# A change to a kernel

A Trainium2 kernel in Tile for eight cores. Each change is traced through the code before it is run; then its result is given, and at the end why.

## The inputs

From the reference program:

~~~python
kernel_name = 'mk_decoder_postln_d1_seqx_r4_0f1b91'
~~~

The reference program's inputs, by name, type and shape, before any split over the cores:

~~~text
x: bfloat16 [16, 256, 512]
ctx_2048: bfloat16 [16, 256, 512]
L0_attn_Wq: bfloat16 [512, 2048]
L0_attn_bq: bfloat16 [2048]
L0_attn_Wk: bfloat16 [512, 512]
L0_attn_bk: bfloat16 [512]
L0_attn_Wv: bfloat16 [512, 512]
L0_attn_bv: bfloat16 [512]
L0_attn_Wo: bfloat16 [2048, 512]
L0_attn_bo: bfloat16 [512]
L0_xattn_w: bfloat16 [512]
L0_xattn_u: bfloat16 [512]
L0_ffn_W: bfloat16 [512, 512]
L0_ffn_bias: bfloat16 [512]
L0_ffn_rw1: bfloat16 [64, 512]
L0_ffn_rb1: bfloat16 [64]
L0_ffn_rw2: bfloat16 [32, 64]
L0_ffn_rb2: bfloat16 [32]
L0_ffn_A: bfloat16 [16, 16, 512]
L0_ffn_B: bfloat16 [16, 512, 16]
L0_ffn_gates: bfloat16 [16]
~~~

## The kernel

This version passes the check below.

~~~python
import numpy as np
import ml_dtypes
import concourse.bass as bass
from concourse import mybir
from concourse.kernels.custom_comms.mesh import tile_mesh_allgather_device
BF = mybir.dt.bfloat16
F = mybir.dt.float32
U32 = mybir.dt.uint32
A = mybir.ActivationFunctionType
OP = mybir.AluOpType
RG = [list(range(8))]
SH = ("core_a", "core_b", "hbm")
H, HKV, D, G = 16, 4, 128, 4
SCALE = 0.25
EPS = 1e-5
SAFE = 2.0 ** 60
def input_shard_spec():
    return {"x": (SH, None, None), "ctx_2048": (SH, None, None)}
def _consts():
    d = np.arange(128)
    eye = np.eye(128)
    rot = np.zeros((128, 128))
    rot[d[0::2], d[1::2]] = -1.0
    rot[d[1::2], d[0::2]] = 1.0
    theta = 1.0 / 10000.0 ** (np.arange(0, 128, 2, dtype=np.float64) / 128)
    ang = np.arange(256)[None, :] * np.repeat(theta, 2)[:, None]
    sgn = np.where(d % 2 == 0, -1.0, 1.0)[:, None]
    e0 = np.zeros((128, 128))
    e0[0, :] = 1.0
    iota = np.broadcast_to(np.repeat(np.arange(16), 16)[None, :], (128, 256))
    return np.concatenate([eye, rot.T, e0, np.cos(ang), np.sin(ang), sgn * np.sin(ang), iota],
                          axis=1).astype(ml_dtypes.bfloat16)
def kernel(tc, ins, outs):
    nc = tc.nc
    V, S, T, P, SY = nc.vector, nc.scalar, nc.tensor, nc.gpsimd, nc.sync
    with tc.sbuf_pool(name="cst", bufs=1) as cs, tc.sbuf_pool(name="wk", bufs=2) as wk, \
            tc.sbuf_pool(name="act", bufs=3) as ac, \
            tc.psum_pool(name="mm", bufs=3) as pm, tc.psum_pool(name="po", bufs=2) as po, \
            tc.psum_pool(name="tp", bufs=2) as tpp, tc.psum_pool(name="ch", bufs=1) as pch:
        S.preload_act_table_set("natural_log_exp_and_others")
        warm = cs.tile([128, 512], BF, name="warm")
        V.memset(warm[:], 0.0)
        csa = cs.tile([128, 384], BF, name="csa")
        csb = cs.tile([128, 1024], BF, name="csb")
        tabs = nc.inline_tensor(_consts(), name="tables")
        xT = cs.tile([128, 4, 512], BF, name="xT")
        SY.dma_start_transpose(out=xT[:], in_=ins["x"][:].flatten_outer_dims())
        wk_s = cs.tile([128, 4, 512], BF, tag="sA", name="wk_s")
        SY.dma_start(out=wk_s[:], in_=ins["L0_attn_Wk"][:].rearrange("(n p) c -> p n c", p=128))
        SY.dma_start(out=csa[:], in_=tabs[:, 0:384])
        vec = cs.tile([32, 128], BF, name="vec")
        P.memset(vec[:], 0.0)
        P.dma_start(out=vec[16:20, :], in_=ins["L0_attn_bk"][:].rearrange("(h d) -> h d", d=128))
        P.dma_start(out=vec[0:16, :], in_=ins["L0_attn_bq"][:].rearrange("(h d) -> h d", d=128))
        P.dma_start(out=vec[20:24, :], in_=ins["L0_xattn_w"][:].rearrange("(h d) -> h d", d=128))
        P.dma_start(out=vec[24:28, :], in_=ins["L0_xattn_u"][:].rearrange("(h d) -> h d", d=128))
        P.dma_start(out=vec[28:29, 0:64], in_=ins["L0_ffn_rb1"][:].unsqueeze(0))
        SY.dma_start(out=csb[:], in_=tabs[:, 384:1408])
        wv_s = cs.tile([128, 4, 512], BF, tag="sB", name="wv_s")
        SY.dma_start(out=wv_s[:], in_=ins["L0_attn_Wv"][:].rearrange("(n p) c -> p n c", p=128))
        rowb = cs.tile([128, 3, 512], BF, name="rowb")
        V.memset(rowb[:], 0.0)
        for i, n in enumerate(("L0_attn_bv", "L0_attn_bo", "L0_ffn_bias")):
            P.dma_start(out=rowb[0:1, i, :], in_=ins[n][:].unsqueeze(0))
        rw2 = cs.tile([32, 64], BF, name="rw2")
        P.dma_start(out=rw2[:], in_=ins["L0_ffn_rw2"][:])
        rg = cs.tile([128, 2, 16], BF, name="rg")
        P.dma_start(out=rg[64:65, 0, :], in_=ins["L0_ffn_rb2"][0:16].unsqueeze(0))
        P.dma_start(out=rg[64:65, 1, :], in_=ins["L0_ffn_gates"][:].unsqueeze(0))
        wq_s = cs.tile([128, 4, 4, 512], BF, tag="bA", name="wq_s")
        for g in range(4):
            SY.dma_start(out=wq_s[:, g], in_=ins["L0_attn_Wq"][:, g * 512:(g + 1) * 512].rearrange("(n p) c -> p n c", p=128))
        wo_s = cs.tile([128, 16, 512], BF, tag="bB", name="wo_s")
        xn = cs.tile([128, 4, 512], BF, name="xn")
        vT = cs.tile([128, 4, 512], BF, name="vT")
        wT = cs.tile([128, 4, 512], BF, name="wT")
        aT = cs.tile([128, 4, 256], BF, name="aT")
        r1T = cs.tile([128, 4, 64], BF, name="r1T")
        bsb = cs.tile([128, 16, 4, 16], BF, name="bsb")
        def wo_load(q):
            SY.dma_start(out=wo_s[:, q * 4:(q + 1) * 4, :], in_=ins["L0_attn_Wo"][q * 512:(q + 1) * 512, :].rearrange("(n p) c -> p n c", p=128))
        def late_loads(k):
            if k == 0:
                wo_load(1)
            elif k == 1:
                wo_load(2)
                wo_load(3)
            elif k == 2:
                SY.dma_start(out=xn[:], in_=ins["x"][:].flatten_outer_dims().rearrange("(n p) c -> p n c", p=128))
                SY.dma_start_transpose(out=vT[:], in_=ins["ctx_2048"][:].flatten_outer_dims())
            elif k == 3:
                SY.dma_start_transpose(out=wT[:], in_=ins["L0_ffn_W"][:])
                SY.dma_start_transpose(out=r1T[:], in_=ins["L0_ffn_rw1"][:])
            elif k == 4:
                SY.dma_start_transpose(out=aT[:], in_=ins["L0_ffn_A"][:].flatten_outer_dims())
                SY.dma_start(out=bsb[:], in_=ins["L0_ffn_B"][:].rearrange("e (p j) r -> p e j r", j=4))
        wo_load(0)
        eye, rotT, e0 = (csa[:, i * 128:(i + 1) * 128] for i in range(3))
        cosb, sinb, sgnb = (csb[:, 256 * i:256 * (i + 1)] for i in range(3))
        iota = csb[:, 768:1024]
        def rep(tab, n):
            return tab.unsqueeze(1).to_broadcast([128, n, 256])
        def mm(shape=(128, 512), dt=F):
            return pm.tile(list(shape), dt, tag="mm", name="mm")
        def ch(shape=(128, 512), dt=F):
            return pch.tile(list(shape), dt, tag="ch", name="ch")
        wp = mm()
        for i in range(10):
            T.matmul(wp[:], lhsT=warm[:, 0:128], rhs=warm[:], start=(i == 0), stop=(i == 9))
        epst = cs.tile([128, 1], F, name="epst")
        V.memset(epst[:], EPS)
        vp = tpp.tile([128, 32], BF, tag="tp", name="vp")
        T.transpose(vp[:], vec[:], eye[0:32, 0:32])
        vc = cs.tile([128, 32], F, name="vc")
        V.tensor_copy(out=vc[:], in_=vp[:])
        cn = cs.tile([128, 4], F, name="cn")
        V.tensor_tensor(out=cn[:], in0=vc[:, 20:24], in1=vc[:, 24:28], op=OP.add)
        V.tensor_scalar(out=cn[:], in0=cn[:], scalar1=-1.0, scalar2=None, op0=OP.mult)
        kr = cs.tile([128, 4, 512], BF, name="kr")
        kcs = {}
        def kproj(j):
            p = mm()
            for c in range(4):
                T.matmul(p[:], lhsT=wk_s[:, c, j * 128:(j + 1) * 128], rhs=xT[:, c, :], start=(c == 0), stop=(c == 3))
            kb = ac.tile([128, 2, 256], BF, tag="kb", name="kb", bufs=2)
            S.activation(out=kb[:], in_=p[:].rearrange("p (b t) -> p b t", b=2), func=A.Identity, bias=vc[:, 16 + j:17 + j])
            kc = ac.tile([128, 2, 256], BF, tag="kc", name="kc", bufs=3)
            ks = ac.tile([128, 2, 256], BF, tag="ks", name="ks", bufs=3)
            V.tensor_tensor(out=kc[:], in0=kb[:], in1=rep(cosb, 2), op=OP.mult)
            V.tensor_tensor(out=ks[:], in0=kb[:], in1=rep(sinb, 2), op=OP.mult)
            kcs[j] = kc, ks
        def krope(j):
            kc, ks = kcs[j]
            p1 = mm()
            T.matmul(p1[:], lhsT=eye, rhs=kc[:].rearrange("p b t -> p (b t)"), start=True, stop=False)
            T.matmul(p1[:], lhsT=rotT, rhs=ks[:].rearrange("p b t -> p (b t)"), start=False, stop=True)
            V.tensor_copy(out=kr[:, j, :], in_=p1[:])
        va = cs.tile([128, 4, 4, 130], BF, name="va")
        P.memset(va[:, :, :, 128:130], 1.0)
        def vproj(tt):
            p = mm()
            for c in range(4):
                T.matmul(p[:], lhsT=xT[:, c, tt * 128:(tt + 1) * 128], rhs=wv_s[:, c, :], start=(c == 0), stop=False)
            T.matmul(p[:], lhsT=e0, rhs=rowb[:, 0, :], start=False, stop=True)
            S.activation(out=va[:, tt, :, 0:128], in_=p[:].rearrange("p (j d) -> p j d", j=4), func=A.Copy)
        bp = cs.tile([128, 2, 128, 4], BF, name="bp")
        r2 = cs.tile([128, 16], BF, name="r2")
        hs = [cs.tile([128, 128], BF, name=f"hs{k}") for k in range(2)]
        def prep_ffn():
            for hf in range(2):
                tp = tpp.tile([128, 4, 128], BF, tag="tp", name="tpB")
                for o4 in range(4):
                    src = wk.tile([128, 128], BF, tag="bsrc", name="bsrc")
                    P.tensor_copy(out=src[:].rearrange("p (e r) -> p e r", r=16), in_=bsb[:, hf * 8:(hf + 1) * 8, o4, :])
                    T.transpose(tp[:, o4, :], src[:], eye)
                S.activation(out=bp[:, hf].rearrange("p a j -> p j a"), in_=tp[:], func=A.Copy)
            tp = tpp.tile([64, 32], BF, tag="tp", name="tpR")
            T.transpose(tp[:], rw2[:], eye[0:32, 0:32])
            P.memset(r2[64:128, :], 0.0)
            V.tensor_copy(out=r2[0:64, :], in_=tp[:, 0:16])
            V.tensor_tensor(out=r2[64:65, :], in0=rg[64:65, 0, :], in1=rg[64:65, 1, :], op=OP.add)
            for k in range(2):
                P.memset(hs[k][64:128, :], 0.0)
                P.memset(hs[k][64:65, :], 1.0)
        qr = [cs.tile([128, 4, 4, 256], BF, name=f"qr{b}") for b in range(2)]
        mark = {}
        def qproj(b, g):
            qb = ac.tile([128, 4, 256], BF, tag="qb", name="qb")
            qw = ac.tile([128, 4, 256], BF, tag="qw", name="qw")
            for jp in range(2):
                p = mm((128, 2, 256))
                for jj in range(2):
                    j = jp * 2 + jj
                    for c in range(4):
                        T.matmul(p[:, jj, :], lhsT=wq_s[:, g, c, j * 128:(j + 1) * 128], rhs=xT[:, c, b * 256:(b + 1) * 256],
                                 start=(c == 0), stop=(c == 3))
                    S.activation(out=qb[:, j, :], in_=p[:, jj, :], func=A.Identity, bias=vc[:, g * 4 + j:g * 4 + j + 1])
            SY.dma_start(out=qw[0:128:2], in_=qb[1:128:2])
            last = SY.dma_start(out=qw[1:128:2], in_=qb[0:128:2])
            with tc.issue_after(last.ins):
                late_loads(b * 4 + g)
            V.tensor_tensor(out=qr[b][:, g], in0=qb[:], in1=rep(cosb, 4), op=OP.mult)
            V.tensor_tensor(out=qw[:], in0=qw[:], in1=rep(sgnb, 4), op=OP.mult)
            mark[b, g] = V.tensor_tensor(out=qr[b][:, g], in0=qr[b][:, g], in1=qw[:], op=OP.add).ins
        on = [cs.tile([128, 4, 4, 128], BF, name=f"on{tt}") for tt in range(4)]
        rl = cs.tile([128, 2, 4, 2, 4], F, name="rl")
        def attn(b, g):
            P0 = ac.tile([128, 4, 256], BF, tag="P0", name="P0", bufs=2)
            P1 = ac.tile([128, 4, 128], BF, tag="P1", name="P1", bufs=2)
            q = qr[b][:, g]
            s0 = b * 256
            for jp in range(2):
                p = mm((128, 2, 256))
                for jj in range(2):
                    T.matmul(p[:, jj], lhsT=kr[:, jp * 2 + jj, s0:s0 + 128], rhs=q[:, jp * 2 + jj, :], start=True, stop=True)
                S.activation(out=P0[:, jp * 2:jp * 2 + 2, :], in_=p[:], func=A.Exp, scale=SCALE)
            P.affine_select(out=P0[:, :, 0:128], in_=P0[:, :, 0:128], pattern=[[0, 4], [1, 128]], compare_op=OP.is_ge, fill=0.0, base=0, channel_multiplier=-1)
            p = mm((128, 4, 128))
            for j in range(4):
                T.matmul(p[:, j], lhsT=kr[:, j, s0 + 128:s0 + 256], rhs=q[:, j, 128:256], start=True, stop=True)
            S.activation(out=P1[:], in_=p[:], func=A.Exp, scale=SCALE)
            P.affine_select(out=P1[:], in_=P1[:], pattern=[[0, 4], [1, 128]], compare_op=OP.is_ge, fill=0.0, base=0, channel_multiplier=-1)
            for th in range(2):
                for jp in range(2):
                    o = po.tile([128, 2, 256], F, tag="o", name="o")
                    for jj in range(2):
                        j = jp * 2 + jj
                        T.matmul(o[:, jj, 0:129], lhsT=P0[:, j, th * 128:(th + 1) * 128], rhs=va[:, b * 2, j, 0:129], start=True, stop=(th == 0))
                        if th == 1:
                            T.matmul(o[:, jj, 0:129], lhsT=P1[:, j, :], rhs=va[:, b * 2 + 1, j, 0:129], start=False, stop=True)
                    r = rl[:, b, g, th, jp * 2:jp * 2 + 2]
                    V.reciprocal(r, o[:, :, 128])
                    V.tensor_tensor(out=on[b * 2 + th][:, g, jp * 2:jp * 2 + 2, :], in0=o[:, :, 0:128],
                                    in1=r.unsqueeze(2).to_broadcast([128, 2, 128]), op=OP.mult)
        def slow_attn(b, g):
            q = qr[b][:, g]
            for th in range(2):
                tt, ns = b * 2 + th, th + 1
                ss = ac.tile([128, 4, 256], F, tag="ss", name="ss", bufs=1)
                for st in range(ns):
                    p = mm((128, 4, 128))
                    for j in range(4):
                        s0 = b * 256 + st * 128
                        T.matmul(p[:, j], lhsT=q[:, j, th * 128:(th + 1) * 128], rhs=kr[:, j, s0:s0 + 128], start=True, stop=True)
                    S.activation(out=ss[:, :, st * 128:(st + 1) * 128], in_=p[:], func=A.Copy, scale=SCALE)
                diag = ss[:, :, th * 128:(th + 1) * 128]
                P.affine_select(out=diag, in_=diag, pattern=[[0, 4], [-1, 128]], compare_op=OP.is_ge, fill=-1e30, base=0, channel_multiplier=1)
                mx = ac.tile([128, 4], F, tag="mx", name="mx", bufs=1)
                V.tensor_reduce(out=mx[:], in_=ss[:, :, 0:ns * 128], axis=mybir.AxisListType.X, op=OP.max)
                V.tensor_tensor(out=ss[:, :, 0:ns * 128], in0=ss[:, :, 0:ns * 128],
                                in1=mx[:].unsqueeze(2).to_broadcast([128, 4, ns * 128]), op=OP.subtract)
                pn = ac.tile([128, 4, 256], BF, tag="P0", name="pn", bufs=2)
                S.activation(out=pn[:, :, 0:ns * 128], in_=ss[:, :, 0:ns * 128], func=A.Exp)
                pt = ac.tile([128, 2, 4, 128], BF, tag="qb", name="pt")
                for st in range(ns):
                    tp = tpp.tile([128, 4, 128], BF, tag="tp", name="tps")
                    for j in range(4):
                        T.transpose(tp[:, j, :], pn[:, j, st * 128:(st + 1) * 128], eye)
                    V.tensor_copy(out=pt[:, st], in_=tp[:])
                for jp in range(2):
                    o = po.tile([128, 2, 256], F, tag="o", name="os")
                    for jj in range(2):
                        j = jp * 2 + jj
                        for st in range(ns):
                            T.matmul(o[:, jj, 0:129], lhsT=pt[:, st, j, :], rhs=va[:, b * 2 + st, j, 0:129], start=(st == 0), stop=(st == ns - 1))
                    r = ac.tile([128, 2], F, tag="rs", name="rs", bufs=1)
                    V.reciprocal(r[:], o[:, :, 128])
                    V.tensor_tensor(out=on[tt][:, g, jp * 2:jp * 2 + 2, :], in0=o[:, :, 0:128],
                                    in1=r[:].unsqueeze(2).to_broadcast([128, 2, 128]), op=OP.mult)
        def softmax_flag():
            flat = rl[:].rearrange("p a b c d -> p (a b c d)")
            ex = wk.tile([128, 2], F, tag="ex", name="ex")
            V.tensor_reduce(out=ex[:, 0:1], in_=flat, axis=mybir.AxisListType.X, op=OP.max)
            V.tensor_reduce(out=ex[:, 1:2], in_=flat, axis=mybir.AxisListType.X, op=OP.min)
            bad = wk.tile([128, 2], BF, tag="bad", name="bad")
            V.tensor_scalar(out=bad[:, 0:1], in0=ex[:, 0:1], scalar1=SAFE, scalar2=None, op0=OP.is_gt)
            V.tensor_scalar(out=bad[:, 1:2], in0=ex[:, 1:2], scalar1=1.0 / SAFE, scalar2=None, op0=OP.is_lt)
            pf = ch((1, 2))
            T.matmul(pf[:], lhsT=va[:, 0, 0, 128:129], rhs=bad[:], start=True, stop=True)
            fl = wk.tile([1, 1], F, tag="fl", name="fl")
            V.tensor_reduce(out=fl[:], in_=pf[:], axis=mybir.AxisListType.X, op=OP.add)
            fi = wk.tile([1, 1], mybir.dt.int32, tag="flag", name="flag")
            V.tensor_copy(out=fi[:], in_=fl[:])
            return nc.values_load(fi[0:1, 0:1], min_val=0, max_val=256)
        def ln(ps, out, fast=False):
            st = wk.tile([128, 6], F, tag="st", name="st")
            mv = wk.tile([128, 2], F, tag="mv", name="mv")
            V.bn_stats(out=st[:], in_=ps)
            V.bn_aggr(out=mv[:], in_=st[:])
            lv = wk.tile([128, 1], F, tag="lv", name="lv")
            S.activation(out=lv[:], in_=mv[:, 1:2], func=A.Ln, bias=epst[:])
            rs = wk.tile([128, 1], F, tag="rs", name="rs")
            S.activation(out=rs[:], in_=lv[:], func=A.Exp, scale=-0.5)
            if fast:
                V.tensor_scalar(out=out, in0=ps, scalar1=mv[:, 0:1], scalar2=rs[:], op0=OP.subtract, op1=OP.mult)
            else:
                nm = wk.tile([128, 1], F, tag="nm", name="nm")
                V.scalar_tensor_tensor(out=nm[:], in0=mv[:, 0:1], scalar=-1.0, in1=rs[:], op0=OP.mult, op1=OP.mult)
                S.activation(out=out, in_=ps, func=A.Identity, scale=rs[:], bias=nm[:])
        x1a = cs.tile([128, 4, 512], BF, tag="sA", name="x1a")
        x1 = [x1a[:, tt, :] for tt in range(4)]
        x1Ta = cs.tile([128, 4, 4, 128], BF, name="x1Ta")
        x1T = [x1Ta[:, tt] for tt in range(4)]
        def attn_out(tt):
            oT = wk.tile([128, 16, 128], BF, tag="oT", name="oT")
            p = mm()
            T.matmul(p[:], lhsT=eye, rhs=xn[:, tt, :], start=True, stop=False)
            T.matmul(p[:], lhsT=e0, rhs=rowb[:, 1, :], start=False, stop=False)
            for q in range(2):
                tp = tpp.tile([128, 8, 128], BF, tag="tp", name="tpo")
                for i in range(8):
                    h = q * 8 + i
                    T.transpose(tp[:, i, :], on[tt][:, h // 4, h % 4, :], eye)
                if q == 0 and tt == 3:
                    V.tensor_copy(out=oT[:, 0:8, :], in_=tp[:])
                else:
                    S.activation(out=oT[:, q * 8:q * 8 + 8, :], in_=tp[:], func=A.Copy)
            for h in range(16):
                T.matmul(p[:], lhsT=oT[:, h, :], rhs=wo_s[:, h, :], start=False, stop=(h == 15))
            ln(p[:], x1[tt][:], fast=(tt == 3))
            tp = tpp.tile([128, 4, 128], BF, tag="tp", name="tpx")
            for c in range(4):
                T.transpose(tp[:, c, :], x1[tt][:, c * 128:(c + 1) * 128], eye)
            if tt < 2:
                S.activation(out=x1T[tt][:], in_=tp[:], func=A.Copy)
            else:
                V.tensor_copy(out=x1T[tt][:], in_=tp[:])
        prev = {}
        x2a = cs.tile([128, 4, 512], BF, tag="sB", name="x2a")
        x2 = [x2a[:, tt, :] for tt in range(4)]
        x2T = [cs.tile([128, 4, 128], BF, name=f"x2T_{tt}") for tt in range(4)]
        def wkv(tt):
            b, th = tt // 2, tt % 2
            o_ = wk.tile([128, 4, 129], F, tag="ob", name="ob")
            p_ = wk.tile([128, 4, 129], BF, tag="pb", name="pb")
            q_ = wk.tile([128, 4, 129], BF, tag="qbs", name="qbs")
            a2 = wk.tile([128, 4, 129], F, tag="a2", name="a2")
            e2 = wk.tile([128, 4, 129], BF, tag="e2", name="e2")
            ev = wk.tile([128, 4, 129], BF, tag="ev", name="ev")
            P.memset(a2[:, :, 0:1], 0.0)
            for t_, init, pv in zip((o_, ev, e2), (-1e38, 0.0, 0.0), prev.get(b, (None,) * 3)):
                if th == 0:
                    P.memset(t_[:, :, 0:1], init)
                else:
                    P.tensor_copy(out=t_[:, :, 0:1], in_=pv[:, :, 128:129])
            prev[b] = (o_, p_, q_)
            k = x1T[tt]
            v = vT[:, :, tt * 128:(tt + 1) * 128]
            dl = wk.tile([128, 4, 128], F, tag="dl", name="dl")
            gg = wk.tile([128, 4, 128], F, tag="gg", name="gg")
            ff = wk.tile([128, 4, 128], BF, tag="ff", name="ff")
            t1 = wk.tile([128, 4, 128], BF, tag="t1", name="t1")
            t2 = wk.tile([128, 4, 128], BF, tag="t2", name="t2")
            lt = wk.tile([128, 4, 128], F, tag="lt", name="lt")
            rc = wk.tile([128, 4, 128], BF, tag="rc", name="rc")
            y = wk.tile([128, 4, 128], BF, tag="y", name="y")
            nh = 2
            VP = P if tt < 2 else V
            w_ = 4 // nh
            for hh in range(nh):
                cc = slice(hh * w_, (hh + 1) * w_)
                for c in range(hh * w_, (hh + 1) * w_):
                    V.tensor_tensor_scan(out=o_[:, c, 1:129], data0=k[:, c, :], data1=vc[:, 20 + c:21 + c].to_broadcast([128, 128]),
                                         initial=o_[:, c, 0:1], op0=OP.max, op1=OP.add)
                VP.tensor_tensor(out=dl[:, cc], in0=k[:, cc], in1=o_[:, cc, 0:128], op=OP.subtract)
                S.activation(out=a2[:, cc, 1:129], in_=dl[:, cc], func=A.Exp, scale=-1.0)
                VP.tensor_scalar(out=gg[:, cc], in0=dl[:, cc], scalar1=0.0, scalar2=None, op0=OP.min)
                S.activation(out=e2[:, cc, 1:129], in_=gg[:, cc], func=A.Exp)
                for c in range(hh * w_, (hh + 1) * w_):
                    S.activation(out=ff[:, c, :], in_=dl[:, c, :], func=A.Exp, scale=-1.0, bias=cn[:, c:c + 1])
            for hh in range(nh):
                cc = slice(hh * w_, (hh + 1) * w_)
                def flat(t_):
                    return t_[:, cc].rearrange("p c t -> p (c t)")
                V.tensor_scalar(out=a2[:, cc, 1:129], in0=a2[:, cc, 1:129], scalar1=1.0, scalar2=None, op0=OP.min)
                V.tensor_tensor_scan(out=flat(q_), data0=flat(a2), data1=flat(e2), initial=0.0, op0=OP.mult, op1=OP.add)
                VP.tensor_scalar(out=ff[:, cc], in0=ff[:, cc], scalar1=1e13, scalar2=None, op0=OP.min)
                V.tensor_tensor(out=t2[:, cc], in0=ff[:, cc], in1=q_[:, cc, 0:128], op=OP.mult)
                S.activation(out=lt[:, cc], in_=t2[:, cc], func=A.Ln, bias=1.0)
                S.activation(out=rc[:, cc], in_=lt[:, cc], func=A.Exp, scale=-1.0)
                VP.tensor_tensor(out=ev[:, cc, 1:129], in0=e2[:, cc, 1:129], in1=v[:, cc], op=OP.mult)
                V.tensor_tensor_scan(out=flat(p_), data0=flat(a2), data1=flat(ev), initial=0.0, op0=OP.mult, op1=OP.add)
                V.tensor_tensor(out=t1[:, cc], in0=ff[:, cc], in1=p_[:, cc, 0:128], op=OP.mult)
                VP.tensor_tensor(out=t1[:, cc], in0=t1[:, cc], in1=v[:, cc], op=OP.add)
            for hh in range(nh):
                cc = slice(hh * w_, (hh + 1) * w_)
                V.tensor_tensor(out=y[:, cc], in0=t1[:, cc], in1=rc[:, cc], op=OP.mult)
            p = ch() if tt < 2 else mm()
            T.matmul(p[:], lhsT=eye, rhs=x1[tt][:], start=True, stop=False)
            for c in range(4):
                T.matmul(p[:, c * 128:(c + 1) * 128], lhsT=y[:, c, :], rhs=eye, start=False, stop=(c == 3))
            ln(p[:], x2[tt][:], fast=(tt == 3))
            tp = tpp.tile([128, 4, 128], BF, tag="tp", name="tpy")
            for c in range(4):
                T.transpose(tp[:, c, :], x2[tt][:, c * 128:(c + 1) * 128], eye)
            if tt < 3:
                S.activation(out=x2T[tt][:], in_=tp[:], func=A.Copy)
            else:
                V.tensor_copy(out=x2T[tt][:], in_=tp[:])
        o_dram = outs[0][:].rearrange("(r b) (h q) c -> b h q r c", b=2, h=2)
        evs = [None]
        def ffn(tt):
            xk = x2T[tt]
            mc = ch if tt < 2 else mm
            ph = mc((64, 128))
            for c in range(4):
                T.matmul(ph[:], lhsT=r1T[:, c, :], rhs=xk[:, c, :], start=(c == 0), stop=(c == 3))
            hb = wk.tile([64, 128], F, tag="hb", name="hb")
            hm = wk.tile([64, 128], F, tag="hm", name="hm")
            V.tensor_scalar(out=hm[:], in0=ph[:], scalar1=vc[0:64, 28:29], scalar2=-40.0, op0=OP.add, op1=OP.max)
            V.tensor_scalar(out=hb[:], in0=ph[:], scalar1=vc[0:64, 28:29], scalar2=None, op0=OP.add)
            S.activation(out=hm[:], in_=hm[:], func=A.Exp, scale=-1.0)
            S.activation(out=hm[:], in_=hm[:], func=A.Ln, bias=1.0)
            S.activation(out=hm[:], in_=hm[:], func=A.Exp, scale=-1.0)
            hv = hs[tt % 2]
            V.tensor_tensor(out=hv[0:64, :], in0=hb[:], in1=hm[:], op=OP.mult)
            pl = mc((128, 16))
            T.matmul(pl[:], lhsT=hv[:], rhs=r2[:], start=True, stop=True)
            m8 = wk.tile([128, 8], F, tag="m8", name="m8")
            i8 = wk.tile([128, 8], U32, tag="i8", name="i8")
            V.max(out=m8[:], in_=pl[:])
            sw = wk.tile([128, 4], F, tag="sw", name="sw")
            S.activation(out=sw[:, 2:3], in_=m8[:, 0:1], func=A.Exp, scale=-1.0, bias=m8[:, 1:2])
            S.activation(out=sw[:, 3:4], in_=sw[:, 2:3], func=A.Ln, bias=1.0)
            S.activation(out=sw[:, 0:1], in_=sw[:, 3:4], func=A.Exp, scale=-1.0)
            V.max_index(out=i8[:], in_max=m8[:], in_values=pl[:])
            fi = wk.tile([128, 2], F, tag="fi", name="fi")
            V.tensor_copy(out=fi[:], in_=i8[:, 0:2])
            V.tensor_tensor(out=sw[:, 1:2], in0=sw[:, 0:1], in1=sw[:, 2:3], op=OP.mult)
            def base():
                pb_ = mc()
                for c in range(4):
                    T.matmul(pb_[:], lhsT=xk[:, c, :], rhs=wT[:, c, :], start=(c == 0), stop=False)
                T.matmul(pb_[:], lhsT=eye, rhs=x2[tt][:], start=False, stop=False)
                T.matmul(pb_[:], lhsT=e0, rhs=rowb[:, 2, :], start=False, stop=False)
                return pb_
            if tt > 1:
                pb_ = base()
            pa = mc((128, 2, 128))
            for hf in range(2):
                for c in range(4):
                    T.matmul(pa[:, hf, :], lhsT=aT[:, c, hf * 128:(hf + 1) * 128], rhs=xk[:, c, :], start=(c == 0), stop=(c == 3))
            xa = wk.tile([128, 2, 128], BF, tag="xa", name="xa")
            S.activation(out=xa[:], in_=pa[:], func=A.Copy)
            c0 = wk.tile([128, 256], BF, tag="c0", name="c0")
            c1 = wk.tile([128, 256], BF, tag="c1", name="c1")
            V.tensor_scalar(out=c0[:], in0=iota, scalar1=fi[:, 0:1], scalar2=sw[:, 0:1], op0=OP.is_equal, op1=OP.mult)
            V.tensor_scalar(out=c1[:], in0=iota, scalar1=fi[:, 1:2], scalar2=sw[:, 1:2], op0=OP.is_equal, op1=OP.mult)
            pc = mc((128, 2, 128))
            for hf in range(2):
                T.matmul(pc[:, hf, :], lhsT=c0[:, hf * 128:(hf + 1) * 128], rhs=eye, start=True, stop=False)
                T.matmul(pc[:, hf, :], lhsT=c1[:, hf * 128:(hf + 1) * 128], rhs=eye, start=False, stop=True)
            wx = wk.tile([128, 2, 128], BF, tag="wx", name="wx")
            V.tensor_tensor(out=wx[:], in0=xa[:], in1=pc[:], op=OP.mult)
            if tt < 2:
                pb_ = base()
            for hf in range(2):
                T.matmul(pb_[:], lhsT=wx[:, hf, :], rhs=bp[:, hf].rearrange("p a j -> p (a j)"), start=False, stop=(hf == 1))
            ln(pb_[:], mines[tt][:], fast=(tt == 3))
        mines = [cs.tile([128, 512], BF, name=f"mine{tt}") for tt in range(4)]
        def send(tt):
            mine = mines[tt]
            if tt % 2 == 0:
                evs[0] = cs.tile([128, 2, 8, 512], BF, tag="bA" if tt == 0 else "bB", name=f"every{tt}")
            every = evs[0][:, tt % 2]
            tile_mesh_allgather_device(tc, every, mine[:], "R p f -> S p R f", replica_groups=RG)
            SY.dma_start(out=o_dram[tt // 2, tt % 2], in_=every)
        for j in range(4):
            kproj(j)
            if j >= 2:
                krope(j - 2)
        for tt in range(2):
            vproj(tt)
            krope(tt + 2)
        qproj(0, 0)
        vproj(2)
        vproj(3)
        qproj(0, 1)
        qproj(0, 2)
        attn(0, 0)
        qproj(0, 3)
        attn(0, 1)
        qproj(1, 0)
        attn(0, 2)
        qproj(1, 1)
        attn(0, 3)
        attn_out(0)
        qproj(1, 2)
        attn_out(1)
        attn(1, 0)
        qproj(1, 3)
        attn(1, 1)
        wkv(0)
        attn(1, 2)
        with tc.issue_after(mark[1, 1]):
            prep_ffn()
        attn(1, 3)
        flag = softmax_flag()
        attn_out(2)
        wkv(1)
        with tc.If(flag > 0):
            for b in range(2):
                for g in range(4):
                    slow_attn(b, g)
            for tt in range(3):
                attn_out(tt)
            wkv(0)
            wkv(1)
        attn_out(3)
        wkv(2)
        ffn(0)
        send(0)
        wkv(3)
        ffn(1)
        send(1)
        ffn(2)
        send(2)
        ffn(3)
        send(3)
~~~

## The check

Each version is built for the chip and then run in the instruction-level simulator with its race detector on. The run must end, and the outputs must be finite and agree with the reference within bounds. A version can fail by a data race, a semaphore race, a deadlock, NaN or inf, wrong values, a read of memory that it has not written, or a refusal by the build. The simulator fills memory that was never written with NaN and refuses most reads of bytes that still belong to an earlier tile. Tile gives a tile its slot at its first write; tiles of one tag take their slots in the order in which the code first writes them, while other ready work may be reordered; a deadlock over slots is found when the kernel is built.

## Change 1, to the kernel above

~~~diff
--- before.py
+++ after.py
@@ -81,20 +81,24 @@
             SY.dma_start(out=wo_s[:, q * 4:(q + 1) * 4, :], in_=ins["L0_attn_Wo"][q * 512:(q + 1) * 512, :].rearrange("(n p) c -> p n c", p=128))
         def late_loads(k):
             if k == 0:
-                wo_load(1)
+                SY.dma_start(out=xn[:], in_=ins["x"][:].flatten_outer_dims().rearrange("(n p) c -> p n c", p=128))
             elif k == 1:
-                wo_load(2)
-                wo_load(3)
+                SY.dma_start_transpose(out=vT[:], in_=ins["ctx_2048"][:].flatten_outer_dims())
             elif k == 2:
-                SY.dma_start(out=xn[:], in_=ins["x"][:].flatten_outer_dims().rearrange("(n p) c -> p n c", p=128))
-                SY.dma_start_transpose(out=vT[:], in_=ins["ctx_2048"][:].flatten_outer_dims())
+                SY.dma_start_transpose(out=wT[:], in_=ins["L0_ffn_W"][:])
             elif k == 3:
-                SY.dma_start_transpose(out=wT[:], in_=ins["L0_ffn_W"][:])
                 SY.dma_start_transpose(out=r1T[:], in_=ins["L0_ffn_rw1"][:])
+                SY.dma_start_transpose(out=aT[:], in_=ins["L0_ffn_A"][:].flatten_outer_dims())
             elif k == 4:
-                SY.dma_start_transpose(out=aT[:], in_=ins["L0_ffn_A"][:].flatten_outer_dims())
                 SY.dma_start(out=bsb[:], in_=ins["L0_ffn_B"][:].rearrange("e (p j) r -> p e j r", j=4))
-        wo_load(0)
+        for q in range(4):
+            wo_load(q)
+        def ix(t, i):
+            if isinstance(i, int):
+                return t[:, i]
+            v = t[:, bass.ds(i, 1)]
+            names = " ".join("abcd"[:len(v.shape) - 2])
+            return v.rearrange(f"p o {names} -> p (o {names.split()[0]}) {' '.join(names.split()[1:])}")
         eye, rotT, e0 = (csa[:, i * 128:(i + 1) * 128] for i in range(3))
         cosb, sinb, sgnb = (csb[:, 256 * i:256 * (i + 1)] for i in range(3))
         iota = csb[:, 768:1024]
@@ -162,7 +166,7 @@
             for k in range(2):
                 P.memset(hs[k][64:128, :], 0.0)
                 P.memset(hs[k][64:65, :], 1.0)
-        qr = [cs.tile([128, 4, 4, 256], BF, name=f"qr{b}") for b in range(2)]
+        qr = cs.tile([128, 8, 4, 256], BF, name="qr")
         mark = {}
         def qproj(b, g):
             qb = ac.tile([128, 4, 256], BF, tag="qb", name="qb")
@@ -179,15 +183,15 @@
             last = SY.dma_start(out=qw[1:128:2], in_=qb[0:128:2])
             with tc.issue_after(last.ins):
                 late_loads(b * 4 + g)
-            V.tensor_tensor(out=qr[b][:, g], in0=qb[:], in1=rep(cosb, 4), op=OP.mult)
+            V.tensor_tensor(out=qr[:, b * 4 + g], in0=qb[:], in1=rep(cosb, 4), op=OP.mult)
             V.tensor_tensor(out=qw[:], in0=qw[:], in1=rep(sgnb, 4), op=OP.mult)
-            mark[b, g] = V.tensor_tensor(out=qr[b][:, g], in0=qr[b][:, g], in1=qw[:], op=OP.add).ins
-        on = [cs.tile([128, 4, 4, 128], BF, name=f"on{tt}") for tt in range(4)]
+            mark[b, g] = V.tensor_tensor(out=qr[:, b * 4 + g], in0=qr[:, b * 4 + g], in1=qw[:], op=OP.add).ins
+        on = cs.tile([128, 4, 16, 128], BF, name="on")
         rl = cs.tile([128, 2, 4, 2, 4], F, name="rl")
         def attn(b, g):
             P0 = ac.tile([128, 4, 256], BF, tag="P0", name="P0", bufs=2)
             P1 = ac.tile([128, 4, 128], BF, tag="P1", name="P1", bufs=2)
-            q = qr[b][:, g]
+            q = qr[:, b * 4 + g]
             s0 = b * 256
             for jp in range(2):
                 p = mm((128, 2, 256))
@@ -210,18 +214,18 @@
                             T.matmul(o[:, jj, 0:129], lhsT=P1[:, j, :], rhs=va[:, b * 2 + 1, j, 0:129], start=False, stop=True)
                     r = rl[:, b, g, th, jp * 2:jp * 2 + 2]
                     V.reciprocal(r, o[:, :, 128])
-                    V.tensor_tensor(out=on[b * 2 + th][:, g, jp * 2:jp * 2 + 2, :], in0=o[:, :, 0:128],
+                    V.tensor_tensor(out=on[:, b * 2 + th, g * 4 + jp * 2:g * 4 + jp * 2 + 2, :], in0=o[:, :, 0:128],
                                     in1=r.unsqueeze(2).to_broadcast([128, 2, 128]), op=OP.mult)
         def slow_attn(b, g):
-            q = qr[b][:, g]
+            q = ix(qr, b * 4 + g)
             for th in range(2):
-                tt, ns = b * 2 + th, th + 1
+                ns = th + 1
                 ss = ac.tile([128, 4, 256], F, tag="ss", name="ss", bufs=1)
                 for st in range(ns):
-                    p = mm((128, 4, 128))
+                    p = ch((128, 4, 128))
                     for j in range(4):
-                        s0 = b * 256 + st * 128
-                        T.matmul(p[:, j], lhsT=q[:, j, th * 128:(th + 1) * 128], rhs=kr[:, j, s0:s0 + 128], start=True, stop=True)
+                        T.matmul(p[:, j], lhsT=q[:, j, th * 128:(th + 1) * 128], rhs=kr[:, j, bass.ds(b * 256 + st * 128, 128)],
+                                 start=True, stop=True)
                     S.activation(out=ss[:, :, st * 128:(st + 1) * 128], in_=p[:], func=A.Copy, scale=SCALE)
                 diag = ss[:, :, th * 128:(th + 1) * 128]
                 P.affine_select(out=diag, in_=diag, pattern=[[0, 4], [-1, 128]], compare_op=OP.is_ge, fill=-1e30, base=0, channel_multiplier=1)
@@ -242,11 +246,12 @@
                     for jj in range(2):
                         j = jp * 2 + jj
                         for st in range(ns):
-                            T.matmul(o[:, jj, 0:129], lhsT=pt[:, st, j, :], rhs=va[:, b * 2 + st, j, 0:129], start=(st == 0), stop=(st == ns - 1))
+                            T.matmul(o[:, jj, 0:129], lhsT=pt[:, st, j, :], rhs=ix(va, b * 2 + st)[:, j, 0:129],
+                                     start=(st == 0), stop=(st == ns - 1))
                     r = ac.tile([128, 2], F, tag="rs", name="rs", bufs=1)
                     V.reciprocal(r[:], o[:, :, 128])
-                    V.tensor_tensor(out=on[tt][:, g, jp * 2:jp * 2 + 2, :], in0=o[:, :, 0:128],
-                                    in1=r[:].unsqueeze(2).to_broadcast([128, 2, 128]), op=OP.mult)
+                    V.tensor_tensor(out=on[:, bass.ds(b * 2 + th, 1), bass.ds(g * 4 + jp * 2, 2), :].rearrange("p o j d -> p (o j) d"),
+                                    in0=o[:, :, 0:128], in1=r[:].unsqueeze(2).to_broadcast([128, 2, 128]), op=OP.mult)
         def softmax_flag():
             flat = rl[:].rearrange("p a b c d -> p (a b c d)")
             ex = wk.tile([128, 2], F, tag="ex", name="ex")
@@ -278,33 +283,36 @@
                 V.scalar_tensor_tensor(out=nm[:], in0=mv[:, 0:1], scalar=-1.0, in1=rs[:], op0=OP.mult, op1=OP.mult)
                 S.activation(out=out, in_=ps, func=A.Identity, scale=rs[:], bias=nm[:])
         x1a = cs.tile([128, 4, 512], BF, tag="sA", name="x1a")
-        x1 = [x1a[:, tt, :] for tt in range(4)]
         x1Ta = cs.tile([128, 4, 4, 128], BF, name="x1Ta")
-        x1T = [x1Ta[:, tt] for tt in range(4)]
-        def attn_out(tt):
+        def attn_mm(tt, p=None, split=False):
             oT = wk.tile([128, 16, 128], BF, tag="oT", name="oT")
-            p = mm()
-            T.matmul(p[:], lhsT=eye, rhs=xn[:, tt, :], start=True, stop=False)
+            if p is None:
+                p = mm()
+            T.matmul(p[:], lhsT=eye, rhs=ix(xn, tt), start=True, stop=False)
             T.matmul(p[:], lhsT=e0, rhs=rowb[:, 1, :], start=False, stop=False)
             for q in range(2):
                 tp = tpp.tile([128, 8, 128], BF, tag="tp", name="tpo")
                 for i in range(8):
-                    h = q * 8 + i
-                    T.transpose(tp[:, i, :], on[tt][:, h // 4, h % 4, :], eye)
-                if q == 0 and tt == 3:
+                    T.transpose(tp[:, i, :], ix(on, tt)[:, q * 8 + i, :], eye)
+                if q == 0 and split:
                     V.tensor_copy(out=oT[:, 0:8, :], in_=tp[:])
                 else:
                     S.activation(out=oT[:, q * 8:q * 8 + 8, :], in_=tp[:], func=A.Copy)
             for h in range(16):
                 T.matmul(p[:], lhsT=oT[:, h, :], rhs=wo_s[:, h, :], start=False, stop=(h == 15))
-            ln(p[:], x1[tt][:], fast=(tt == 3))
+            return p
+        def attn_ln(tt, p):
+            x1 = ix(x1a, tt)
+            ln(p[:], x1, fast=isinstance(tt, int) and tt == 3)
             tp = tpp.tile([128, 4, 128], BF, tag="tp", name="tpx")
             for c in range(4):
-                T.transpose(tp[:, c, :], x1[tt][:, c * 128:(c + 1) * 128], eye)
-            if tt < 2:
-                S.activation(out=x1T[tt][:], in_=tp[:], func=A.Copy)
+                T.transpose(tp[:, c, :], x1[:, c * 128:(c + 1) * 128], eye)
+            if isinstance(tt, int) and tt < 2:
+                S.activation(out=ix(x1Ta, tt), in_=tp[:], func=A.Copy)
             else:
-                V.tensor_copy(out=x1T[tt][:], in_=tp[:])
+                V.tensor_copy(out=ix(x1Ta, tt), in_=tp[:])
+        def attn_out(tt):
+            attn_ln(tt, attn_mm(tt))
         prev = {}
         x2a = cs.tile([128, 4, 512], BF, tag="sB", name="x2a")
         x2 = [x2a[:, tt, :] for tt in range(4)]
@@ -324,7 +332,7 @@
                 else:
                     P.tensor_copy(out=t_[:, :, 0:1], in_=pv[:, :, 128:129])
             prev[b] = (o_, p_, q_)
-            k = x1T[tt]
+            k = x1Ta[:, tt]
             v = vT[:, :, tt * 128:(tt + 1) * 128]
             dl = wk.tile([128, 4, 128], F, tag="dl", name="dl")
             gg = wk.tile([128, 4, 128], F, tag="gg", name="gg")
@@ -366,7 +374,7 @@
                 cc = slice(hh * w_, (hh + 1) * w_)
                 V.tensor_tensor(out=y[:, cc], in0=t1[:, cc], in1=rc[:, cc], op=OP.mult)
             p = ch() if tt < 2 else mm()
-            T.matmul(p[:], lhsT=eye, rhs=x1[tt][:], start=True, stop=False)
+            T.matmul(p[:], lhsT=eye, rhs=x1a[:, tt], start=True, stop=False)
             for c in range(4):
                 T.matmul(p[:, c * 128:(c + 1) * 128], lhsT=y[:, c, :], rhs=eye, start=False, stop=(c == 3))
             ln(p[:], x2[tt][:], fast=(tt == 3))
@@ -476,17 +484,18 @@
             prep_ffn()
         attn(1, 3)
         flag = softmax_flag()
-        attn_out(2)
+        attn_ln(2, attn_mm(2))
         wkv(1)
+        p3 = attn_mm(3, split=True)
         with tc.If(flag > 0):
-            for b in range(2):
-                for g in range(4):
+            with tc.For_i(0, 2) as b:
+                with tc.For_i(0, 4) as g:
                     slow_attn(b, g)
-            for tt in range(3):
-                attn_out(tt)
+            with tc.For_i(0, 4) as t:
+                attn_ln(t, attn_mm(t, p3))
             wkv(0)
             wkv(1)
-        attn_out(3)
+        attn_ln(3, p3)
         wkv(2)
         ffn(0)
         send(0)
~~~

### Trace

1. The diff, in order.
- `late_loads`: `xn`, `vT`, `wT`, `r1T`/`aT` and `bsb` move to k = 0 to 4, and all four `wo_load` calls are written early.
- `ix(t, i)`: a new helper, an integer index or `bass.ds(i, 1)` with the unit dim folded.
- `qr`: two tiles become one `[128, 8, 4, 256]`. `on`: four become one `[128, 4, 16, 128]`.
- `slow_attn`: register indices into `qr`, `kr`, `va` and `on`; scores move from tag "mm" to tag "ch".
- `attn_out` splits into `attn_mm` (takes an optional PSUM tile) and `attn_ln`. The lists `x1` and `x1T` go.
- Schedule: `p3 = attn_mm(3, split=True)` runs before the `tc.If`; inside it are three `For_i` loops, the last refilling `p3`; `attn_ln(3, p3)` follows.

2. Moved loads: is each buffer still written before its first read? `xn` is written at k = 0, in `qproj(0, 0)`; its first read is `attn_out(0)`, after `qproj(1, 1)`. `vT` (k = 1) is first read in `wkv(0)`. `wT`, `r1T` and `aT` (k = 2, 3) are read in `ffn(0)`. `bsb` (k = 4, `qproj(1, 0)`) is read in `prep_ffn`, written in the code later. `wo_s` gets q = 0..3, covering heads 0..15, before `attn_out(0)`. Every reader follows its writer, so the tracked read-after-write edges close this.

3. Do the transposing DMAs form two streams, which the Trainium skill's DMA page says corrupt each other silently? All are `SY.dma_start_transpose`, so they are one SP stream. The mesh allgather comes later in `send`, after the transposed data has been consumed by `ffn`. Nothing here adds a second stream.

4. Sizes. `qr` was 2 × 4·4·256·2 = 2 × 8192 bytes; now 8·4·256·2 = 16384. `on` was 4 × 4096; now 4·16·128·2 = 16384. No growth. Index mapping: old `on[b*2+th][:, g, jp*2]` is head g*4 + jp*2, matching `g * 4 + jp * 2`. The old reader used h // 4, h % 4; the new one uses `q * 8 + i`, the same head.

5. `ix` shapes by hand. For `qr`, `t[:, ds(i,1)]` is [128, 1, 4, 256]; names are "a b"; the pattern is "p o a b -> p (o a) b", giving [128, 4, 256], the shape that `q[:, j, ...]` expects. For `va`, [128, 1, 4, 130] becomes [128, 4, 130]. For `xn` and `x1a`, [128, 1, 512] has one name and becomes [128, 512]. For `on`, [128, 16, 128]; for `x1Ta`, [128, 4, 128], equal to `tp`. All agree.

6. The write `on[:, bass.ds(b * 2 + th, 1), bass.ds(g * 4 + jp * 2, 2), :]` folds a unit dim of step 2048 with a dim of step 128 and count 2. Can that merge? With count 1 the outer step addresses nothing, so [128, 2, 128] at step 128 is exact. The code of `rearrange` is not printed; that is a residual doubt only.

7. Bounds. b is 0..1, g 0..3. Index b*4+g reaches 7 of 8; b*2+st reaches 3 of 4; b*256+128+128 reaches 512; heads g*4+2+2 reach 16; t reaches 3. None exceeds its tile. Partition dim 0 is never register-indexed, and the offsets are whole bf16 elements. The new register-held PSUM addresses are none: `p`, `o`, `tp` and `p3` are indexed statically.

8. PSUM. Banks: mm 3 + po 2 + tp 2 + ch 1 = 8, unchanged. `p3` holds one mm bank from before the If until `attn_ln(3, p3)`. Does the body need mm slots behind it? `slow_attn` takes `ch`, `po` and `tpp`; `attn_mm(t, p3)` skips `mm()`; `attn_ln` takes only `tpp`; `wkv(0)` and `wkv(1)` take `ch()` since tt < 2. So no mm tile is requested there at all. The single "ch" slot: each score tile is read by its `S.activation` before the next; `softmax_flag`'s `pf` was consumed earlier. No cycle forms over slots.

9. `p3` contents on both branches. Not taken: the matmuls of tt = 3 on `on` of tt = 3, all written by `attn(1, 0..3)` before. Taken: t = 0, `start=True` on the eye matmul overwrites the full 512 columns, then `e0`, then 16 heads; `attn_ln(0, p3)` reads it. At t = 1 the start matmul must follow that read; the default back edge is a drain and full barrier. At t = 3 `p3` again holds row block 3, from the slow `on`, and the later `attn_ln(3, p3)` normalises it. The loop's own `attn_ln(3)` writes `x1a` slot 3 only to be rewritten. Both branches agree with the old order.

10. Is the accumulation group safe? The Trainium skill's PSUM page states that the first matmul clears the bank's bits over the quadrants it writes; M is 128 and N 512, so the whole bank starts anew on every trip. `p3` owns its bank, so no other group interleaves.

11. Slots in the loops. "ss", "mx" and ac's "rs" have bufs=1 and each th consumes them before the next write; `pn` (tag "P0", 2) and `pt` (tag "qb", 3) have their earlier users finished in `attn` and `qproj`. `oT` has two slots: `attn_mm(3)` has used its own before the body. No tile allocated in a loop is read after it.

12. `prev` in the body. `wkv(0)` has th = 0 and memsets its column; `wkv(1)` reads `prev[0]` from the body's `wkv(0)`. Afterwards `wkv(2)` is b = 1, th = 0, and takes no carried tile. Removed names `x1` and `x1T`: `wkv` now uses `x1a[:, tt]` and `x1Ta[:, tt]`; no leftover use remains in the printed text.

13. Tags "sA", "sB", "bA" and "bB": `x1a` still follows `wk_s`, and `every2` takes "bB" only in `send(2)`, after the last `wo_s` reads (body loop and `attn_mm(3)`). Order unchanged.

14. Weighing. The riskiest new access is `p3`, filled before the If and conditionally refilled in a loop; `attn_mm(t, p3)` with its `start=True`, and a last trip of t = 3, close it. What remains is builder behaviour around nested loops in an If and the unit-dim fold, with no printed line against either. The forecast is a pass.

Verdict before the run: it passes the check (chance of passing: 80 in 100).

### Result

The version passed the check.

## Why change 1 passed

A near version deadlocked:

~~~text
concourse.bass_interp.DeadlockException: Deadlock detected!
Tile mm_1322 (needed by I-1297, BassTileLoopBlock from kernel.py::491) is waiting for a slot of tag 'mm' (without tag= or offset=, a tile's tag is its name) of pool 'mm' (bufs=3); only 1 of that tag's slots is held (by mm_1257), but this control-flow block can't start until as many are free as its body uses.
If the tiles on a line above must be live at the same time, raise bufs= for their tag or give some of them another tag.
Core 0 deadlocked waiting for tile slot mm_1322 (space=PSUM, bytes=262144, tag=Some("mm_mm_104")) in instruction I-1297
[cut]
~~~

From that version to this one:

~~~diff
--- before.py
+++ after.py
@@ -223,5 +223,5 @@
                 ss = ac.tile([128, 4, 256], F, tag="ss", name="ss", bufs=1)
                 for st in range(ns):
-                    p = mm((128, 4, 128))
+                    p = ch((128, 4, 128))
                     for j in range(4):
                         T.matmul(p[:, j], lhsT=q[:, j, th * 128:(th + 1) * 128], rhs=kr[:, j, bass.ds(b * 256 + st * 128, 128)],
~~~

The easiest place to break was the PSUM budget inside `tc.If(flag > 0)`. `p3 = attn_mm(3, split=True)` takes an "mm" bank before the If and keeps it until `attn_ln(3, p3)` after it, so one of the three slots is held across the whole block. The message states the deciding rule: a control-flow block "can't start until as many are free as its body uses".

In the near version `slow_attn` wrote `p = mm((128, 4, 128))`. Per call that is one tile for th = 0 and two for th = 1, three "mm" tiles in a body. With bufs=3 the loop block needed all three slots free, while one stayed held by mm_1257, which by the code can only be `p3`, whose last reader comes after the block. The block could never start.

With `p = ch((128, 4, 128))` the loop body asks for no "mm" slot. The rest of the If asks for none either: `attn_mm(t, p3)` reuses the bank, `attn_ln` takes only the "tp" tag in PSUM, and `wkv(0)` and `wkv(1)` take `ch()` because tt < 2. The single "ch" slot can be free by then: `pf` was read in `softmax_flag` to compute the flag itself, and the later "ch" tile of the `wkv(1)` before the If is read by that call's own `ln`. In the old kernel nothing of tag "mm" was held across the If, because `attn_out(3)` came after it.

On a chip. No chip run of this version is shown, and a pass in the simulator leaves that open.

The trace in hindsight. Step 8 decided it: `p3` holds one "mm" bank across the If and "no mm tile is requested there at all". It did not state the rule that a block waits for its body's slots to be free before it starts; the message supplies that. Steps 8 and 9 cover the `p3` hold and refill. Step 3 is wrong that `ffn` has consumed the transposed data before `send`: `wkv(3)` and `ffn(1)` still read `vT`, `wT`, `r1T` and `aT` after `send(0)`, though those transposes have landed by then. Step 1 lists `r1T` and `bsb` as moved, though they keep k = 3 and k = 4. Steps 5 and 6 rested on a guess about `rearrange` on register slices, and step 14 left nested loops in an If open; the build accepted both. No run shows whether the simulated input took the slow branch.

To carry over. When a PSUM tile is made live across an If or a loop whose body does not use it, count the slots of its tag that the block's body uses: those plus the held ones must fit in bufs, since the block cannot start until they are free.
